# A change to a kernel

A Trainium2 kernel in Tile for eight cores. Each change is traced through the code before it is run; then its result is given, and at the end why.

## The inputs

From the reference program:

~~~python
kernel_name = 'mk_macaron_d1_jaxref_r4_bfa9d4'
~~~

The reference program's inputs, by name, type and shape, before any split over the cores:

~~~text
L0_attn_x: bfloat16 [8, 512, 256]
L0_attn_Wk: bfloat16 [256, 256]
L0_attn_Wq: bfloat16 [256, 256]
L0_attn_Wv: bfloat16 [256, 256]
L0_attn_Wo: bfloat16 [256, 256]
L0_attn_bo: bfloat16 [256]
L0_ffn_gate_w: bfloat16 [8, 256]
L0_ffn_shared_gate: bfloat16 [512, 256]
L0_ffn_shared_up: bfloat16 [512, 256]
L0_ffn_shared_down: bfloat16 [256, 512]
L0_ffn_r_gate: bfloat16 [8, 512, 256]
L0_ffn_r_up: bfloat16 [8, 512, 256]
L0_ffn_r_down: bfloat16 [8, 256, 512]
~~~

## The kernel

This version passes the check below.

~~~python
import concourse.bass as bass
import concourse.tile as tile
from concourse import mybir
from concourse.replica_groups import CoreAddress, get_dma_mask_from_physical, logical_to_physical_core_id
BF = mybir.dt.bfloat16
F16 = mybir.dt.float16
F32 = mybir.dt.float32
ALU = mybir.AluOpType
ACTF = mybir.ActivationFunctionType
AX = mybir.AxisListType
ALL = ("core_a", "core_b", "hbm")
def input_shard_spec():
    return {
        "L0_attn_x": (ALL, None, None),
        "L0_ffn_r_gate": (ALL, None, None),
        "L0_ffn_r_up": (ALL, None, None),
        "L0_ffn_r_down": (ALL, None, None),
    }
def A(t):
    return t[tuple(slice(None) for _ in t.shape)]
def bc(ap, dim, n):
    shape = list(ap.shape)
    shape[dim] = n
    return ap.broadcast_to(shape)
class K:
    def __init__(self, tc, ins, outs):
        self.tc, self.nc, self.ins, self.outs = tc, tc.nc, ins, outs
    def ps(self, shape, dt=F32, tag="ps"):
        self.n += 1
        return self.psum.tile(shape, dt, name=f"{tag}{self.n}", tag=tag)
    def sb(self, shape, dt, name, tag=None):
        return self.sbuf.tile(shape, dt, name=name, tag=tag or name)
    def consts(self):
        nc = self.nc
        sb = self.sb
        import numpy as np
        import ml_dtypes
        p = np.arange(128)
        cols = {}
        cols["idb"] = np.eye(128)
        cols["U"] = (p[:, None] < p[None, :]).astype(float)
        cols["ist"] = (p[:, None] % 64 == np.arange(64)[None]).astype(float)
        cols["i13"] = np.tile(cols["ist"] * 13.0, (1, 4))
        cols["i7"] = -7.0 * cols["ist"]
        cols["pool16"] = (p[:, None] // 8 == np.arange(16)[None]) * 0.125
        half = (p[:, None] // 64 == np.arange(2)[None]).astype(float)
        cols["bones"] = np.repeat(half, 64, axis=1)
        cols["b32"] = np.repeat(half, 16, axis=1)
        def table(cols, npdt, dt, nm, eng):
            data = np.concatenate(list(cols.values()), axis=1).astype(npdt)
            t = sb([data.shape[0], data.shape[1]], dt, nm)
            eng.dma_start(out=t[:], in_=A(nc.inline_tensor(data, name="tab_" + nm)))
            o = 0
            for k, v in cols.items():
                setattr(self, k, t[:, o:o + v.shape[1]])
                o += v.shape[1]
        table({"idb": cols.pop("idb")}, ml_dtypes.bfloat16, BF, "cid", nc.sync)
        def later():
            fc = {}
            fc["sid"] = p[:, None] + 128.0 * np.arange(8)[None]
            fc["rev8"] = np.tile(8.0 - np.arange(8)[None], (128, 4))
            fc["eps"] = np.full((128, 1), 1e-5)
            fc["mask8"] = (p[:, None] // 16 == np.arange(8)[None]).astype(float)
            fc["hm"] = half
            table(fc, np.float32, F32, "cf32", nc.sync)
            self.rev8 = self.rev8.rearrange("p (a b) -> p a b", a=4)
            table(cols, ml_dtypes.bfloat16, BF, "cbf", nc.sync)
            self.i13 = self.i13.rearrange("p (a b) -> p a b", a=4)
            self.bones = self.bones.rearrange("p (a b) -> p a b", a=2)
            self.b32 = self.b32.rearrange("p (a b) -> p a b", a=2)
            hc = {"idh": np.eye(128), "iotas": np.tile(np.arange(1024.0)[None], (128, 1))}
            table(hc, np.float16, F16, "cf16", nc.sync)
            k16 = np.arange(16)
            table({"ind": -np.repeat(np.eye(16), 64, axis=1)}, ml_dtypes.bfloat16, BF, "cind", nc.sync)
            self.ind = self.ind.rearrange("p (a b) -> p a b", a=16)
            table({"dm": -np.repeat(np.eye(8), 128, axis=1)}, ml_dtypes.bfloat16, BF, "cdm", nc.sync)
            self.dm = self.dm.rearrange("p (a b) -> p a b", a=8)
        self.ones = sb([128, 128], BF, "ones")
        nc.vector.memset(self.ones[:], 1.0)
        self.onesh = sb([128, 128], F16, "onesh")
        nc.vector.memset(self.onesh[:], 1.0)
        return later
    def copy(self, eng, out, in_):
        if eng == "a":
            self.nc.scalar.copy(out, in_)
        else:
            self.nc.vector.tensor_copy(out, in_)
    def wpiece(self, pieces, out, nat, tag="ps"):
        nc = self.nc
        for i0 in range(0, len(pieces), 8):
            part = pieces[i0:i0 + 8]
            pt = self.ps([128, 1024], BF, tag)
            for i, (m, a, j) in enumerate(part):
                nc.tensor.transpose(pt[:, i * 128:(i + 1) * 128], nat[m][:, a, j * 128:(j + 1) * 128], self.idb[:])
            n = len(part) * 128
            k = n // 2
            nc.vector.tensor_copy(out[:, i0 * 128:i0 * 128 + k], pt[:, :k])
            nc.scalar.copy(out[:, i0 * 128 + k:i0 * 128 + n], pt[:, k:n])
    def layernorm(self, x, need_lo, nm):
        nc = self.nc
        st = self.sb([128, 4, 6], F32, nm + "st")
        mv = self.sb([128, 4, 2], F32, nm + "mv")
        rs = self.sb([128, 4], F32, nm + "rs")
        ln = self.sb([128, 4], F32, nm + "ln")
        nmr = self.sb([128, 4], F32, nm + "nmr")
        for c in range(4):
            nc.vector.bn_stats(st[:, c, :], x[:, c, :])
        for c in range(4):
            nc.vector.bn_aggr(mv[:, c, :], st[:, c, :])
        nc.scalar.activation(ln[:], mv[:, :, 1], ACTF.Ln, bias=self.eps[:])
        self.last_exp = nc.scalar.activation(rs[:], ln[:], ACTF.Exp, scale=-0.5)
        nc.vector.scalar_tensor_tensor(nmr[:], mv[:, :, 0], -1.0, rs[:], ALU.mult, ALU.mult)
        hi = self.sb([128, 4, 256], BF, nm + "hi")
        if not need_lo:
            for c in range(4):
                if c % 2:
                    nc.scalar.activation(hi[:, c, :], x[:, c, :], ACTF.Identity, scale=rs[:, c:c + 1], bias=nmr[:, c:c + 1])
                else:
                    nc.vector.tensor_scalar(hi[:, c, :], x[:, c, :], mv[:, c, 0:1], rs[:, c:c + 1], ALU.subtract, ALU.mult)
            return hi, None
        xf = self.sb([128, 4, 256], F32, nm + "xf")
        lo = self.sb([128, 4, 256], BF, nm + "lo")
        for c in range(4):
            nc.scalar.activation(hi[:, c, :], x[:, c, :], ACTF.Identity, scale=rs[:, c:c + 1], bias=nmr[:, c:c + 1])
            nc.vector.tensor_scalar(xf[:, c, :], x[:, c, :], mv[:, c, 0:1], rs[:, c:c + 1], ALU.subtract, ALU.mult)
        for c in range(4):
            nc.vector.tensor_sub(lo[:, c, :], xf[:, c, :], hi[:, c, :])
        return hi, lo
    def xtrans(self, xn, out, engs):
        nc = self.nc
        for h in range(2):
            pt = self.ps([128, 512], BF)
            for c in range(4):
                nc.tensor.transpose(pt[:, c * 128:(c + 1) * 128], xn[:, c, h * 128:(h + 1) * 128], self.idb[:])
            self.copy(engs[h], out[:, h, :], pt[:])
    def wg(self, W, h, f):
        return W[0][:, h * 512 + f * 128:h * 512 + (f + 1) * 128]
    def wu(self, W, h, f):
        if f < 2:
            return W[0][:, 1024 + h * 256 + f * 128:1024 + h * 256 + (f + 1) * 128]
        return W[1][:, h * 256 + (f - 2) * 128:h * 256 + (f - 1) * 128]
    def wd(self, W, f):
        return W[1][:, 512 + f * 256:512 + (f + 1) * 256]
    def ffn(self, x, nm, xout, two_phase):
        nc, tc = self.nc, self.tc
        sb, ps = self.sb, self.ps
        PE = mybir.EngineType.PE
        with tc.manual_schedule(engines={PE}):
            hi, lo = self.layernorm(x, True, "f")
            hT = sb([128, 2, 512], BF, "fhT")
            lT = sb([128, 2, 512], BF, "flT")
            self.xtrans(hi, hT, "da")
            self.xtrans(lo, lT, "ad")
            lg = ps([128, 4, 8])
            for c in range(4):
                k = 0
                for src in (hT, lT):
                    for h in range(2):
                        nc.tensor.matmul(lg[:, c, :], src[:, h, c * 128:(c + 1) * 128], self.gwT[:, h, :], start=(k == 0), stop=(k == 3))
                        k += 1
            mx = sb([128, 4], F32, "mx")
            nc.vector.reduce_max(mx[:], lg[:], AX.X)
            eq = sb([128, 4, 8], F32, "eq")
            nc.vector.tensor_tensor(eq[:], lg[:], bc(mx[:].unsqueeze(2), 2, 8), ALU.is_ge)
            nc.vector.tensor_mul(eq[:], eq[:], self.rev8[:])
            mc = sb([128, 4], F32, "mc")
            nc.vector.reduce_max(mc[:], eq[:], AX.X)
            oh = sb([128, 4, 8], BF, "oh")
            nc.vector.tensor_tensor(oh[:], eq[:], bc(mc[:].unsqueeze(2), 2, 8), ALU.is_equal)
            sc = sb([128, 4], F32, "sc")
            ex = nc.scalar.activation(sc[:], mx[:], ACTF.Exp, scale=-1.0)
            with tc.issue_after(ex.ins):
                pre = nc.scalar.preload_act_table_set("silu_and_others")
            self.last_pre = pre
            nc.vector.tensor_scalar(sc[:], sc[:], 1.0, None, ALU.add)
            nc.vector.reciprocal(sc[:], sc[:])
            def shared_gu(f):
                g_, u_ = ps([128, 512]), ps([128, 512])
                for h in range(2):
                    nc.tensor.matmul(g_[:], self.wg(self.shw, h, f), hT[:, h, :], start=(h == 0), stop=(h == 1))
                for h in range(2):
                    nc.tensor.matmul(u_[:], self.wu(self.shw, h, f), hT[:, h, :], start=(h == 0), stop=(h == 1))
                return g_, u_
            sh = sb([128, 4, 512], BF, "sh")
            def shared_act(f, gu):
                sg = self.sbuf2.tile([128, 512], BF, name=f"ssg{f}{nm}", tag="ssg")
                with tc.issue_after(pre.ins):
                    nc.scalar.activation(sg[:], gu[0][:], ACTF.Silu)
                nc.vector.tensor_mul(sh[:, f, :], gu[1][:], sg[:])
            gu0 = shared_gu(0)
            rk = ps([128, 4, 8])
            for c in range(4):
                nc.tensor.matmul(rk[:, c, :], self.U[:], oh[:, c, :], start=True, stop=(c == 0))
                for c2 in range(c):
                    nc.tensor.matmul(rk[:, c, :], self.ones[:], oh[:, c2, :], start=False, stop=(c2 == c - 1))
            t = sb([128, 4, 8], F32, "rkt")
            nc.vector.tensor_mul(t[:], rk[:], oh[:])
            rank = sb([128, 4], F32, "rank")
            nc.vector.reduce_sum(rank[:], t[:], AX.X)
            slot = sb([128, 4], F32, "slot")
            nc.vector.tensor_scalar(slot[:], mc[:], -128.0, 1024.0, ALU.mult, ALU.add)
            nc.vector.tensor_add(slot[:], slot[:], rank[:])
            ov = sb([128, 4], F32, "ov")
            nc.vector.tensor_scalar(ov[:], rank[:], 128.0, None, ALU.is_ge)
            nc.vector.scalar_tensor_tensor(slot[:], ov[:], 4096.0, slot[:], ALU.mult, ALU.add)
            P = sb([128, 4, 1024], BF, "P", tag="big1")
            for c in range(4):
                nc.vector.tensor_scalar(P[:, c, :], self.iotas[:], slot[:, c:c + 1], sc[:, c:c + 1], ALU.is_equal, ALU.mult)
            dg = sb([128, 4, 128], F16, "dg")
            for c in range(4):
                nc.vector.tensor_scalar(dg[:, c, :], self.idh[:], slot[:, c:c + 1], None, ALU.mult)
            ovs = sb([128, 1], F32, "ovs")
            nc.vector.reduce_sum(ovs[:], ov[:], AX.X)
            ovb = sb([128, 1], BF, "ovb")
            nc.vector.tensor_copy(ovb[:], ovs[:])
            shared_act(0, gu0)
            for f in range(1, 4):
                shared_act(f, shared_gu(f))
            srow_p = ps([128, 512])
            for c in range(4):
                nc.tensor.matmul(srow_p[:, c * 128:(c + 1) * 128], self.onesh[:], dg[:, c, :], start=True, stop=True)
            srow = sb([128, 512], F16, "srow")
            nc.scalar.copy(srow[:], srow_p[:])
            ovp = ps([1, 1])
            nc.tensor.matmul(ovp[:], ovb[:], self.ones[:, 0:1], start=True, stop=True)
            ovi = sb([1, 1], mybir.dt.int32, "ovi")
            nc.vector.tensor_copy(ovi[:], ovp[:])
            PT = sb([128, 8, 512], BF, "PT", tag="big2")
            xsT = sb([128, 2, 1024], BF, "xsT")
            for hf in range(2):
                for h in range(2):
                    pp = ps([128, 512])
                    for c in range(4):
                        nc.tensor.matmul(pp[:], hi[:, c, h * 128:(h + 1) * 128], P[:, c, hf * 512:(hf + 1) * 512], start=(c == 0), stop=(c == 3))
                    self.copy("da"[h], xsT[:, h, hf * 512:(hf + 1) * 512], pp[:])
            fin = []
            for c in range(4):
                y_ = ps([128, 256], tag="pv")
                for f in range(4):
                    nc.tensor.matmul(y_[:], sh[:, f, c * 128:(c + 1) * 128], self.wd(self.shw, f), start=(f == 0), stop=False)
                fin.append(y_)
            ye = sb([128, 8, 256], BF, "ye")
            he = sb([128, 8, 512], BF, "he")
            sg = sb([128, 8, 512], BF, "sg")
            def W(e):
                return (self.wall[0][:, e, :], self.wall[1][:, e, :])
            def gu(p_, base, fn, e, fs):
                for i, f in enumerate(fs):
                    for h in range(2):
                        nc.tensor.matmul(p_[:, i * 128:(i + 1) * 128], fn(W(e), h, f), xsT[:, h, e * 128:(e + 1) * 128], start=(h == 0), stop=(h == 1))
            def silu(e, g_):
                with tc.issue_after(pre.ins):
                    nc.scalar.activation(sg[:, e, :], g_[:], ACTF.Silu)
            def down(e):
                y_ = ps([128, 256])
                for f in range(4):
                    nc.tensor.matmul(y_[:], he[:, e, f * 128:(f + 1) * 128], self.wd(W(e), f), start=(f == 0), stop=(f == 3))
                self.copy("a", ye[:, e, :], y_[:])
                nc.vector.tensor_scalar(PT[:, e, :], srow[:], self.sid[:, e:e + 1], None, ALU.is_equal)
            if two_phase:
                for e in range(8):
                    g_ = ps([128, 512])
                    gu(g_, 0, self.wg, e, range(4))
                    silu(e, g_)
                    u_ = ps([128, 256])
                    gu(u_, 0, self.wu, e, range(2))
                    nc.vector.tensor_mul(he[:, e, :256], u_[:], sg[:, e, :256])
                for e in range(9):
                    if e < 8:
                        u_ = ps([128, 256])
                        gu(u_, 0, self.wu, e, range(2, 4))
                        nc.vector.tensor_mul(he[:, e, 256:], u_[:], sg[:, e, 256:])
                    if e:
                        down(e - 1)
            else:
                for e in range(9):
                    if e < 8:
                        g_ = ps([128, 512])
                        gu(g_, 0, self.wg, e, range(4))
                        silu(e, g_)
                        u_ = ps([128, 512])
                        gu(u_, 0, self.wu, e, range(4))
                        nc.vector.tensor_mul(he[:, e, :], u_[:], sg[:, e, :])
                    if e:
                        down(e - 1)
            self.overflow(ovi, ov, oh, sc, hi, x, pre, nm)
            for c in range(4):
                y_ = fin[c]
                for e in range(8):
                    nc.tensor.matmul(y_[:], PT[:, e, c * 128:(c + 1) * 128], ye[:, e, :], start=False, stop=(e == 7))
                nc.vector.scalar_tensor_tensor(xout[:, c, :], y_[:], 0.5, x[:, c, :], ALU.mult, ALU.add)
    def overflow(self, ovi, ov, oh, sc, hi, x, pre, nm):
        nc, tc = self.nc, self.tc
        sb, ps = self.sb, self.ps
        cnt = nc.values_load(ovi[0:1, 0:1], min_val=0, max_val=512)
        with tc.If(cnt > 0):
            xs = sb([128, 4, 256], BF, "ovxs")
            for c in range(4):
                nc.vector.tensor_scalar(xs[:, c, :], hi[:, c, :], sc[:, c:c + 1], None, ALU.mult)
            xT = sb([128, 2, 512], BF, "ovxT")
            self.xtrans(xs, xT, "da")
            m = sb([128, 4, 8], F32, "ovm")
            nc.vector.tensor_tensor(m[:], oh[:], bc(ov[:].unsqueeze(2), 2, 8), ALU.mult)
            nc.vector.tensor_scalar(m[:], m[:], 0.5, None, ALU.mult)
            for e in range(8):
                W = (self.wall[0][:, e, :], self.wall[1][:, e, :])
                h_ = sb([128, 4, 512], BF, "ovh", tag="xsT")
                for f in range(4):
                    g_, u_ = ps([128, 512]), ps([128, 512])
                    for h in range(2):
                        nc.tensor.matmul(g_[:], self.wg(W, h, f), xT[:, h, :], start=(h == 0), stop=(h == 1))
                    for h in range(2):
                        nc.tensor.matmul(u_[:], self.wu(W, h, f), xT[:, h, :], start=(h == 0), stop=(h == 1))
                    s_ = sb([128, 512], BF, "ovs_")
                    nc.scalar.activation(s_[:], g_[:], ACTF.Silu)
                    nc.vector.tensor_mul(h_[:, f, :], u_[:], s_[:])
                for c in range(4):
                    y_ = ps([128, 256])
                    for f in range(4):
                        nc.tensor.matmul(y_[:], h_[:, f, c * 128:(c + 1) * 128], self.wd(W, f), start=(f == 0), stop=(f == 3))
                    nc.vector.scalar_tensor_tensor(x[:, c, :], y_[:], m[:, c, e:e + 1], x[:, c, :], ALU.mult, ALU.add)
    def attn(self, x1, x2):
        nc = self.nc
        sb, ps = self.sb, self.ps
        xn, _ = self.layernorm(x1, False, "a")
        xlp = ps([128, 2, 64])
        for h in range(2):
            for c in range(4):
                nc.tensor.matmul(xlp[:, h, c * 16:(c + 1) * 16], xn[:, c, h * 128:(h + 1) * 128], self.pool16[:], start=True, stop=True)
        xlT = sb([128, 2, 64], BF, "xlT")
        nc.vector.tensor_copy(xlT[:], xlp[:])
        qlp = ps([128, 2, 64])
        klp = ps([128, 2, 64])
        for dst, w in ((qlp, self.wq), (klp, self.wk)):
            for d in range(2):
                for h in range(2):
                    nc.tensor.matmul(dst[:, d, :], w[:, h, d * 128:(d + 1) * 128], xlT[:, h, :], start=(h == 0), stop=(h == 1))
        klT = sb([128, 2, 64], BF, "klT")
        nc.scalar.copy(klT[:], klp[:])
        qlT = sb([128, 2, 64], BF, "qlT")
        nc.scalar.mul(qlT[:], qlp[:], 0.25)
        QLF = sb([128, 2, 8, 64], BF, "QLF")
        KLF = sb([128, 2, 8, 64], BF, "KLF")
        for d in range(2):
            nc.vector.tensor_tensor(QLF[:, d], bc(qlT[:, d, :].unsqueeze(1), 1, 8), bc(self.mask8[:].unsqueeze(2), 2, 64), ALU.mult)
        for d in range(2):
            nc.gpsimd.tensor_tensor(KLF[:, d], bc(klT[:, d, :].unsqueeze(1), 1, 8), bc(self.mask8[:].unsqueeze(2), 2, 64), ALU.mult)
        X, XT, z, y = [], [], [], []
        for d in range(2):
            l2 = ps([128, 4, 64], tag="pv")
            for g in range(4):
                nc.tensor.matmul(l2[:, g, :], QLF[:, d, 2 * g:2 * g + 2, :], klT[:, d, :], start=True, stop=True)
            m2 = sb([128, 4], F32, f"m2{d}")
            nc.vector.reduce_max(m2[:], l2[:], AX.X)
            s = sb([128, 4, 64], F32, f"s2{d}")
            nc.vector.tensor_tensor(s[:], l2[:], bc(m2[:].unsqueeze(2), 2, 64), ALU.subtract)
            nc.scalar.activation(s[:], s[:], ACTF.Exp)
            r2 = sb([128, 4], F32, f"r2{d}")
            nc.vector.reduce_sum(r2[:], s[:], AX.X)
            nc.vector.reciprocal(r2[:], r2[:])
            Xd = sb([128, 4, 64], BF, f"X{d}")
            nc.vector.tensor_tensor(Xd[:], s[:], bc(r2[:].unsqueeze(2), 2, 64), ALU.mult)
            cs = ps([128, 4, 64], tag="pv")
            nc.tensor.matmul(cs[:], self.bones[:], Xd[:], start=True, stop=True)
            cm = sb([128, 4], F32, f"cm{d}")
            nc.vector.reduce_max(cm[:], cs[:], AX.X)
            nc.vector.reciprocal(cm[:], cm[:])
            xt = ps([128, 4, 64], BF, tag="pv")
            for g in range(4):
                for par in range(2):
                    r = slice(par * 64, par * 64 + 64)
                    nc.tensor.transpose(xt[r, g, :], Xd[r, g, :], self.idb[r, r])
            XTd = sb([128, 4, 64], BF, f"XT{d}")
            nc.scalar.copy(XTd[:], xt[:])
            zd = sb([128, 4, 64], BF, f"z{d}_i")
            yd = sb([128, 4, 64], BF, f"y{d}_i")
            cmb = bc(cm[:].unsqueeze(2), 2, 64)
            nc.vector.tensor_tensor(zd[:], xt[:], cmb, ALU.mult)
            nc.vector.tensor_tensor(yd[:], Xd[:], cmb, ALU.mult)
            X.append(Xd); XT.append(XTd); z.append(zd); y.append(yd)
        def mm(out, pairs):
            for g in range(4):
                for par in range(2):
                    r = slice(par * 64, par * 64 + 64)
                    for i, (l, rr) in enumerate(pairs):
                        lh = l[r, g, :] if len(l.shape) == 3 else l[r, :]
                        nc.tensor.matmul(out[r, g, :], lh, rr[r, g, :], start=(i == 0), stop=(i == len(pairs) - 1))
        def tl(nm, it, d):
            return self.sbuf2.tile([128, 4, 64], BF, name=f"{nm}{d}_{it}", tag=f"{nm}{d}")
        for it in range(6):
            for d in range(2):
                ap = ps([128, 4, 64], tag="pv")
                mm(ap, [(XT[d], z[d])])
                A = tl("A", it, d)
                nc.scalar.copy(A[:], ap[:])
                H = tl("H", it, d)
                nc.vector.scalar_tensor_tensor(H[:], ap[:], -15.0, self.i13[:], ALU.mult, ALU.add)
                a2p = ps([128, 4, 64], tag="pv")
                vtp = ps([128, 4, 64], tag="pv")
                mm(a2p, [(A, A)])
                mm(vtp, [(A, y[d]), (self.i7, y[d])])
                A2 = tl("A2", it, d)
                VT = tl("VT", it, d)
                nc.scalar.copy(A2[:], a2p[:])
                nc.vector.tensor_scalar(VT[:], vtp[:], -1.0, None, ALU.mult)
                zp = ps([128, 4, 64], tag="pv")
                yp = ps([128, 4, 64], tag="pv")
                mm(zp, [(y[d], H), (VT, A2)])
                mm(yp, [(H, y[d]), (A2, VT)])
                zn, yn = tl("z", it, d), tl("y", it, d)
                nc.scalar.mul(zn[:], zp[:], 0.25)
                nc.vector.tensor_scalar(yn[:], yp[:], 0.25, None, ALU.mult)
                z[d], y[d] = zn, yn
        xnT = sb([128, 2, 512], BF, "fhT")
        self.xtrans(xn, xnT, "da")
        qT = sb([128, 2, 512], BF, "qT")
        kT = sb([128, 2, 512], BF, "kT")
        v = sb([128, 4, 8, 33], BF, "v")
        nc.gpsimd.memset(v[:, :, :, 32:33], 1.0)
        for d in range(2):
            for dst, w, i in ((kT, self.wk, 0), (qT, self.wq, 1)):
                p_ = ps([128, 512])
                for h in range(2):
                    nc.tensor.matmul(p_[:], w[:, h, d * 128:(d + 1) * 128], xnT[:, h, :], start=(h == 0), stop=(h == 1))
                if i == 0:
                    nc.vector.tensor_copy(dst[:, d, :], p_[:])
                else:
                    nc.scalar.mul(dst[:, d, :], p_[:], 0.25)
        for c in range(4):
            p_ = ps([128, 8, 32])
            for h in range(2):
                nc.tensor.matmul(p_[:], xnT[:, h, c * 128:(c + 1) * 128], self.wv[:, h, :], start=(h == 0), stop=(h == 1))
            nc.vector.tensor_copy(v[:, c, :, 0:32], p_[:])
        m3 = sb([128, 8], BF, "m3")
        for d in range(2):
            for g in range(4):
                p_ = ps([128, 512])
                nc.tensor.matmul(p_[:], QLF[:, d, 2 * g:2 * g + 2, :], kT[:, d, :], start=True, stop=True)
                nc.vector.reduce_max(m3[:, d * 4 + g:d * 4 + g + 1], p_[:], AX.X)
        m3t_p = ps([8, 128], BF)
        nc.tensor.transpose(m3t_p[:], m3[:], self.idb[:])
        D3 = sb([8, 8, 128], BF, "D3")
        nc.vector.tensor_tensor(D3[:], self.dm[:], bc(m3t_p[:].unsqueeze(1), 1, 8), ALU.mult)
        E3 = sb([128, 4, 2, 512], BF, "E3", tag="big1")
        for c in range(4):
            for d in range(2):
                p_ = ps([128, 512])
                nc.tensor.matmul(p_[:], kT[:, d, c * 128:(c + 1) * 128], QLF[:, d], start=True, stop=False)
                nc.tensor.matmul(p_[:], self.ones[0:8, :], D3[:, d * 4:(d + 1) * 4, :], start=False, stop=True)
                nc.scalar.activation(E3[:, c, d, :], p_[:], ACTF.Exp)
        wp = ps([128, 8, 33])
        for p in range(8):
            for c in range(4):
                nc.tensor.matmul(wp[:, p, :], E3[:, c, p // 4, (p % 4) * 128:(p % 4) * 128 + 128], v[:, c, p, :], start=(c == 0), stop=(c == 3))
        rw = sb([128, 8, 1], F32, "rw")
        nc.vector.reciprocal(rw[:], wp[:, :, 32:33])
        Wst = sb([128, 8, 16], BF, "Wst")
        for par in range(2):
            r = slice(par * 64, par * 64 + 64)
            nc.vector.tensor_tensor(Wst[r], wp[r, :, par * 16:par * 16 + 16], bc(rw[r], 2, 16), ALU.mult)
        m1 = sb([128, 4, 16], BF, "m1")
        for c in range(4):
            for d in range(2):
                p_ = ps([128, 8, 64])
                nc.tensor.matmul(p_[:], qT[:, d, c * 128:(c + 1) * 128], KLF[:, d], start=True, stop=True)
                nc.vector.reduce_max(m1[:, c, d * 8:(d + 1) * 8], p_[:], AX.X)
        m1t_p = ps([16, 512], BF)
        for c in range(4):
            nc.tensor.transpose(m1t_p[:, c * 128:(c + 1) * 128], m1[:, c, :], self.idb[:])
        m1T = sb([16, 512], BF, "m1T")
        nc.vector.tensor_copy(m1T[:], m1t_p[:])
        E1 = sb([128, 8, 512], BF, "E1", tag="big2")
        rden = sb([128, 2, 512], F32, "rden", tag="ye")
        for d in range(2):
            for g in range(4):
                p_ = ps([128, 512])
                nc.tensor.matmul(p_[:], KLF[:, d, 2 * g:2 * g + 2, :], qT[:, d, :], start=True, stop=False)
                nc.tensor.matmul(p_[:], self.ind[:, 2 * (d * 4 + g):2 * (d * 4 + g) + 2, :], m1T[:], start=False, stop=True)
                nc.scalar.activation(E1[:, d * 4 + g, :], p_[:], ACTF.Exp)
            dn = ps([128, 512])
            for g in range(4):
                nc.tensor.matmul(dn[g * 32:(g + 1) * 32, :], self.b32[:], E1[:, d * 4 + g, :], start=True, stop=True)
            nc.vector.reciprocal(rden[:, d, :], dn[:])
        mp = ps([128, 8, 16])
        for p in range(8):
            for par in range(2):
                r = slice(par * 64, par * 64 + 64)
                nc.tensor.matmul(mp[r, p, :], y[p // 4][r, p % 4, :], Wst[r, p, :], start=True, stop=True)
        Mb = sb([128, 8, 2, 16], BF, "Mb")
        for par in range(2):
            nc.vector.tensor_scalar(Mb[:, :, par, :], mp[:], self.hm[:, par:par + 1], None, ALU.mult)
        oT = sb([128, 2, 512], BF, "oT")
        for d in range(2):
            nm_ = ps([128, 512])
            for g in range(4):
                nc.tensor.matmul(nm_[g * 32:(g + 1) * 32, :], Mb[:, d * 4 + g], E1[:, d * 4 + g, :], start=True, stop=True)
            nc.vector.tensor_mul(oT[:, d, :], nm_[:], rden[:, d, :])
        for c in range(4):
            p_ = ps([128, 256])
            nc.tensor.matmul(p_[:], self.ones[0:1, :], self.bo[:], start=True, stop=False)
            for d in range(2):
                nc.tensor.matmul(p_[:], oT[:, d, c * 128:(c + 1) * 128], self.wo[:, d, :], start=False, stop=(d == 1))
            nc.vector.tensor_add(x2[:, c, :], p_[:], x1[:, c, :])
    def run(self):
        tc, nc, ins = self.tc, self.nc, self.ins
        self.n = 0
        groups = [list(range(8))]
        with tc.sbuf_pool(name="sbuf", bufs=1) as self.sbuf, tc.sbuf_pool(name="sbuf2", bufs=2) as self.sbuf2, \
                tc.psum_pool(name="psum", bufs=4) as self.psum:
            sb = self.sb
            later = self.consts()
            own, shn = {}, {}
            every = sb([128, 8, 4, 256], BF, "every")
            nc.gpsimd.memset(every[:, 6:8], 0.0)
            def load(d, pre, k, a, eng, key):
                i = ("gate", "up", "down").index(k) + (3 if d is shn else 0)
                d[k] = every[:, i].rearrange("p c f -> p (c f)").rearrange("p (a f) -> p a f", a=a)
                eng.dma_start(out=d[k], in_=A(ins[key]).flatten().rearrange("(a p f) -> p a f", a=a, p=128))
            load(own, "own", "gate", 4, nc.scalar, "L0_ffn_r_gate")
            load(own, "own", "up", 4, nc.sync, "L0_ffn_r_up")
            x = sb([128, 4, 256], BF, "x")
            nc.scalar.dma_start(out=x[:], in_=A(ins["L0_attn_x"]).flatten().rearrange("(c p f) -> p c f", c=4, p=128))
            load(own, "own", "down", 2, nc.scalar, "L0_ffn_r_down")
            gw = sb([8, 256], BF, "gw")
            nc.sync.dma_start(out=gw[:], in_=ins["L0_ffn_gate_w"][:, :])
            later()
            load(shn, "shn", "gate", 4, nc.sync, "L0_ffn_shared_gate")
            load(shn, "shn", "up", 4, nc.scalar, "L0_ffn_shared_up")
            load(shn, "shn", "down", 2, nc.sync, "L0_ffn_shared_down")
            for k in ("q", "k", "v", "o"):
                t = sb([128, 2, 256], BF, "w" + k)
                setattr(self, "w" + k, t)
                nc.sync.dma_start(out=t[:], in_=A(ins["L0_attn_W" + k]).flatten().rearrange("(a p f) -> p a f", a=2, p=128))
            self.bo = sb([1, 256], BF, "bo")
            nc.sync.dma_start(out=self.bo[:], in_=A(ins["L0_attn_bo"]).unsqueeze(0))
            nc.scalar.preload_act_table_set("natural_log_exp_and_others")
            wown = [sb([128, 1536], BF, f"wown{i}") for i in range(2)]
            self.wall = [sb([128, 8, 1536], BF, f"wall{i}") for i in range(2)]
            self.shw = [sb([128, 1536], BF, f"shw{i}") for i in range(2)]
            pa = [("gate", a, j) for j in range(2) for a in range(4)] + [("up", a, j) for j in range(2) for a in range(2)]
            pb = [("up", a, j) for j in range(2) for a in range(2, 4)] + [("down", a, j) for j in range(4) for a in range(2)]
            PE = mybir.EngineType.PE
            with tc.manual_schedule(engines={PE}):
                self.wpiece(pa, wown[0], own)
                self.wpiece(pb, wown[1], own)
                with tc.collective(replica_groups=groups, shared_outs=[self.wall[0][:], self.wall[1][:]], sems=2) as cc:
                    for i in range(2):
                        cc.remote_dma_broadcast_einops(self.wall[i][:], wown[i][:], remote_sem=cc.sems[i], repeat="R p f -> S p R f")
                    for i in range(2):
                        cc.wait_inc(cc.sems[i], 16, acquire=[self.wall[i][:]])
                gp = self.ps([128, 2, 8], BF)
                self.gwT = sb([128, 2, 8], BF, "gwT")
                for h in range(2):
                    nc.tensor.transpose(gp[:, h, :], gw[:, h * 128:(h + 1) * 128], self.idb[0:8, 0:8])
                nc.vector.tensor_copy(self.gwT[:], gp[:])
                self.wpiece(pa, self.shw[0], shn, "pv")
                self.wpiece(pb, self.shw[1], shn, "pv")
            x1 = sb([128, 4, 256], F32, "x1")
            x2 = sb([128, 4, 256], F32, "x2")
            xo = sb([128, 4, 256], BF, "xo")
            self.ffn(x, "f1", x1, True)
            self.attn(x1, x2)
            self.ffn(x2, "f2", xo, False)
            self.send(every, xo, groups)
    def send(self, every, xo, groups):
        tc, nc = self.tc, self.nc
        out = self.outs[0]
        with tc.collective(replica_groups=groups, shared_outs=[every[:]], sems=4) as cc:
            for arm in tc.SwitchCoreId([mybir.EngineType.Pool]):
                r = arm.logical % 8
                base = arm.logical - r
                if r == 0:
                    n = 0
                    for s in range(1, 8):
                        n += bin(self.route(arm, s, 0)[2]).count("1")
                    for c in range(4):
                        cc.wait_inc(cc.sems[c], n, acquire=[every[:, :, c, :]])
                    cc.wait_entry_barrier(synchronizes=[every[:]])
                else:
                    pid, rid, mask = self.route(arm, r, 0)
                    for c in range(4):
                        cc.remote_dma(every[:, r, c, :], xo[:, c, :], remote_sem=cc.sems[c], pid=pid, routing_id=rid, dma_engine_mask=mask)
        for c in range(4):
            nc.scalar.dma_start(out=out[0, c * 128:(c + 1) * 128, :], in_=xo[:, c, :])
            nc.sync.dma_start(out=out[1:8, c * 128:(c + 1) * 128, :].rearrange("r p f -> p r f"), in_=every[:, 1:8, c, :])
    def route(self, arm, src, dst):
        base = arm.logical - arm.logical % 8
        a = logical_to_physical_core_id(base + src, arm.node_id_4)
        b = logical_to_physical_core_id(base + dst, arm.node_id_4)
        to = CoreAddress.from_physical(b)
        return to.pnc, to.rid, get_dma_mask_from_physical(a, b)
def kernel(tc, ins, outs):
    K(tc, ins, outs).run()
~~~

## The check

Each version is built for the chip and then run in the instruction-level simulator with its race detector on. The run must end, and the outputs must be finite and agree with the reference within bounds. A version can fail by a data race, a semaphore race, a deadlock, NaN or inf, wrong values, a read of memory that it has not written, or a refusal by the build. The simulator fills memory that was never written with NaN and refuses most reads of bytes that still belong to an earlier tile. Tile gives a tile its slot at its first write; tiles of one tag take their slots in the order in which the code first writes them, while other ready work may be reordered; a deadlock over slots is found when the kernel is built.

## Change 1, to the kernel above

~~~diff
--- before.py
+++ after.py
@@ -59,7 +59,6 @@
             fc = {}
             fc["sid"] = p[:, None] + 128.0 * np.arange(8)[None]
             fc["rev8"] = np.tile(8.0 - np.arange(8)[None], (128, 4))
-            fc["eps"] = np.full((128, 1), 1e-5)
             fc["mask8"] = (p[:, None] // 16 == np.arange(8)[None]).astype(float)
             fc["hm"] = half
             table(fc, np.float32, F32, "cf32", nc.sync)
@@ -75,6 +74,8 @@
             self.ind = self.ind.rearrange("p (a b) -> p a b", a=16)
             table({"dm": -np.repeat(np.eye(8), 128, axis=1)}, ml_dtypes.bfloat16, BF, "cdm", nc.sync)
             self.dm = self.dm.rearrange("p (a b) -> p a b", a=8)
+        self.eps = sb([128, 1], F32, "eps")
+        nc.vector.memset(self.eps[:], 1e-5)
         self.ones = sb([128, 128], BF, "ones")
         nc.vector.memset(self.ones[:], 1.0)
         self.onesh = sb([128, 128], F16, "onesh")
@@ -96,7 +97,7 @@
             k = n // 2
             nc.vector.tensor_copy(out[:, i0 * 128:i0 * 128 + k], pt[:, :k])
             nc.scalar.copy(out[:, i0 * 128 + k:i0 * 128 + n], pt[:, k:n])
-    def layernorm(self, x, need_lo, nm):
+    def layernorm(self, x, nm, engs):
         nc = self.nc
         st = self.sb([128, 4, 6], F32, nm + "st")
         mv = self.sb([128, 4, 2], F32, nm + "mv")
@@ -108,24 +109,79 @@
         for c in range(4):
             nc.vector.bn_aggr(mv[:, c, :], st[:, c, :])
         nc.scalar.activation(ln[:], mv[:, :, 1], ACTF.Ln, bias=self.eps[:])
-        self.last_exp = nc.scalar.activation(rs[:], ln[:], ACTF.Exp, scale=-0.5)
-        nc.vector.scalar_tensor_tensor(nmr[:], mv[:, :, 0], -1.0, rs[:], ALU.mult, ALU.mult)
+        nc.scalar.activation(rs[:], ln[:], ACTF.Exp, scale=-0.5)
+        if "a" in engs:
+            nc.vector.scalar_tensor_tensor(nmr[:], mv[:, :, 0], -1.0, rs[:], ALU.mult, ALU.mult)
         hi = self.sb([128, 4, 256], BF, nm + "hi")
-        if not need_lo:
-            for c in range(4):
-                if c % 2:
-                    nc.scalar.activation(hi[:, c, :], x[:, c, :], ACTF.Identity, scale=rs[:, c:c + 1], bias=nmr[:, c:c + 1])
-                else:
-                    nc.vector.tensor_scalar(hi[:, c, :], x[:, c, :], mv[:, c, 0:1], rs[:, c:c + 1], ALU.subtract, ALU.mult)
-            return hi, None
-        xf = self.sb([128, 4, 256], F32, nm + "xf")
-        lo = self.sb([128, 4, 256], BF, nm + "lo")
-        for c in range(4):
-            nc.scalar.activation(hi[:, c, :], x[:, c, :], ACTF.Identity, scale=rs[:, c:c + 1], bias=nmr[:, c:c + 1])
-            nc.vector.tensor_scalar(xf[:, c, :], x[:, c, :], mv[:, c, 0:1], rs[:, c:c + 1], ALU.subtract, ALU.mult)
-        for c in range(4):
-            nc.vector.tensor_sub(lo[:, c, :], xf[:, c, :], hi[:, c, :])
+        for c in range(4):
+            if engs[c] == "a":
+                nc.scalar.activation(hi[:, c, :], x[:, c, :], ACTF.Identity, scale=rs[:, c:c + 1], bias=nmr[:, c:c + 1])
+            else:
+                nc.vector.tensor_scalar(hi[:, c, :], x[:, c, :], mv[:, c, 0:1], rs[:, c:c + 1], ALU.subtract, ALU.mult)
+        return hi, rs
+    def split(self, src, nm, shape):
+        hi, lo = self.sb(shape, BF, nm + "_h"), self.sb(shape, BF, nm + "_l")
+        self.nc.vector.tensor_copy(A(hi), src)
+        self.nc.vector.tensor_tensor(A(lo), src, A(hi), ALU.subtract)
         return hi, lo
+    def gate_weights(self, gw):
+        nc, sb = self.nc, self.sb
+        sm = sb([8, 1], F32, "gsm")
+        nc.vector.reduce_sum(sm[:], gw[:], AX.X)
+        nc.vector.tensor_scalar(sm[:], sm[:], 1.0 / 256, None, ALU.mult)
+        gc = sb([8, 256], F32, "gc")
+        nc.vector.tensor_scalar(gc[:], gw[:], sm[:], None, ALU.subtract)
+        parts = self.split(gc[:], "gc", [8, 256])
+        gp = self.ps([128, 2, 2, 8], BF)
+        self.gwT = sb([128, 2, 2, 8], BF, "gwT")
+        for k in range(2):
+            for h in range(2):
+                nc.tensor.transpose(gp[:, k, h, :], parts[k][:, h * 128:(h + 1) * 128], self.idb[0:8, 0:8])
+        nc.vector.tensor_copy(self.gwT[:], gp[:])
+    def logits1(self, xT):
+        lg = self.ps([128, 4, 8])
+        for c in range(4):
+            for k in range(4):
+                self.nc.tensor.matmul(lg[:, c, :], xT[:, k % 2, c * 128:(c + 1) * 128], self.gwT[:, k // 2, k % 2, :], start=(k == 0), stop=(k == 3))
+        return lg
+    def wo_gate(self):
+        nc, sb = self.nc, self.sb
+        tp = self.ps([128, 2, 256], BF)
+        for h in range(2):
+            for d in range(2):
+                nc.tensor.transpose(tp[:, h, d * 128:(d + 1) * 128], self.wo[:, d, h * 128:(h + 1) * 128], self.idb[:])
+        woT = sb([128, 2, 256], BF, "woT")
+        nc.scalar.copy(woT[:], tp[:])
+        bp = self.ps([128, 2], BF)
+        for h in range(2):
+            nc.tensor.transpose(bp[:, h:h + 1], self.bo[:, h * 128:(h + 1) * 128], self.idb[0:1, 0:1])
+        boT = sb([128, 2], BF, "boT")
+        nc.vector.tensor_copy(boT[:], bp[:])
+        gp = self.ps([128, 2, 8])
+        for d in range(2):
+            for k in range(4):
+                nc.tensor.matmul(gp[:, d, :], woT[:, k % 2, d * 128:(d + 1) * 128], self.gwT[:, k // 2, k % 2, :], start=(k == 0), stop=(k == 3))
+        self.wog = self.split(gp[:], "wog", [128, 2, 8])
+        gb = self.ps([1, 8])
+        for k in range(4):
+            nc.tensor.matmul(gb[:], boT[:, k % 2:k % 2 + 1], self.gwT[:, k // 2, k % 2, :], start=(k == 0), stop=(k == 3))
+        self.bog = self.split(gb[:], "bog", [1, 8])
+    def x1_split(self, x1):
+        hi, lo = self.split(x1[:], "x1", [128, 4, 256])
+        self.x1T = [self.sb([128, 2, 512], BF, "x1hT"), self.sb([128, 2, 512], BF, "x1lT")]
+        self.xtrans(hi, self.x1T[0], "aa")
+        self.xtrans(lo, self.x1T[1], "aa")
+    def logits2(self, oT):
+        lg = self.ps([128, 4, 8])
+        nc = self.nc
+        for c in range(4):
+            t = slice(c * 128, (c + 1) * 128)
+            terms = [(self.x1T[i][:, h, t], self.gwT[:, k, h, :]) for i, k in ((0, 0), (0, 1), (1, 0)) for h in range(2)]
+            terms += [(self.ones[0:1, :], b[:]) for b in self.bog]
+            terms += [(oT[:, d, t], w[:, d, :]) for w in self.wog for d in range(2)]
+            for i, (l, r) in enumerate(terms):
+                nc.tensor.matmul(lg[:, c, :], l, r, start=(i == 0), stop=(i == len(terms) - 1))
+        return lg
     def xtrans(self, xn, out, engs):
         nc = self.nc
         for h in range(2):
@@ -141,23 +197,13 @@
         return W[1][:, h * 256 + (f - 2) * 128:h * 256 + (f - 1) * 128]
     def wd(self, W, f):
         return W[1][:, 512 + f * 256:512 + (f + 1) * 256]
-    def ffn(self, x, nm, xout, two_phase):
+    def ffn(self, x, nm, xout, two_phase, logits, engs):
         nc, tc = self.nc, self.tc
         sb, ps = self.sb, self.ps
         PE = mybir.EngineType.PE
         with tc.manual_schedule(engines={PE}):
-            hi, lo = self.layernorm(x, True, "f")
-            hT = sb([128, 2, 512], BF, "fhT")
-            lT = sb([128, 2, 512], BF, "flT")
-            self.xtrans(hi, hT, "da")
-            self.xtrans(lo, lT, "ad")
-            lg = ps([128, 4, 8])
-            for c in range(4):
-                k = 0
-                for src in (hT, lT):
-                    for h in range(2):
-                        nc.tensor.matmul(lg[:, c, :], src[:, h, c * 128:(c + 1) * 128], self.gwT[:, h, :], start=(k == 0), stop=(k == 3))
-                        k += 1
+            lg = logits()
+            hi, rs = self.layernorm(x, "f", engs)
             mx = sb([128, 4], F32, "mx")
             nc.vector.reduce_max(mx[:], lg[:], AX.X)
             eq = sb([128, 4, 8], F32, "eq")
@@ -168,12 +214,17 @@
             oh = sb([128, 4, 8], BF, "oh")
             nc.vector.tensor_tensor(oh[:], eq[:], bc(mc[:].unsqueeze(2), 2, 8), ALU.is_equal)
             sc = sb([128, 4], F32, "sc")
-            ex = nc.scalar.activation(sc[:], mx[:], ACTF.Exp, scale=-1.0)
+            nc.vector.tensor_tensor(sc[:], mx[:], rs[:], ALU.mult)
+            ex = nc.scalar.activation(sc[:], sc[:], ACTF.Exp, scale=-1.0)
             with tc.issue_after(ex.ins):
                 pre = nc.scalar.preload_act_table_set("silu_and_others")
             self.last_pre = pre
             nc.vector.tensor_scalar(sc[:], sc[:], 1.0, None, ALU.add)
             nc.vector.reciprocal(sc[:], sc[:])
+            if two_phase:
+                self.shared_weights()
+            hT = sb([128, 2, 512], BF, "fhT")
+            self.xtrans(hi, hT, "da")
             def shared_gu(f):
                 g_, u_ = ps([128, 512]), ps([128, 512])
                 for h in range(2):
@@ -284,6 +335,8 @@
                     if e:
                         down(e - 1)
             self.overflow(ovi, ov, oh, sc, hi, x, pre, nm)
+            if two_phase:
+                nc.scalar.preload_act_table_set("natural_log_exp_and_others")
             for c in range(4):
                 y_ = fin[c]
                 for e in range(8):
@@ -302,8 +355,10 @@
             m = sb([128, 4, 8], F32, "ovm")
             nc.vector.tensor_tensor(m[:], oh[:], bc(ov[:].unsqueeze(2), 2, 8), ALU.mult)
             nc.vector.tensor_scalar(m[:], m[:], 0.5, None, ALU.mult)
-            for e in range(8):
-                W = (self.wall[0][:, e, :], self.wall[1][:, e, :])
+            with tc.For_i(0, 8) as e:
+                W = [w[:, bass.ds(e, 1), :].rearrange("p a f -> p (a f)") for w in self.wall]
+                me = sb([128, 4, 1], F32, "ovme")
+                nc.vector.tensor_copy(me[:], m[:, :, bass.ds(e, 1)])
                 h_ = sb([128, 4, 512], BF, "ovh", tag="xsT")
                 for f in range(4):
                     g_, u_ = ps([128, 512]), ps([128, 512])
@@ -318,11 +373,13 @@
                     y_ = ps([128, 256])
                     for f in range(4):
                         nc.tensor.matmul(y_[:], h_[:, f, c * 128:(c + 1) * 128], self.wd(W, f), start=(f == 0), stop=(f == 3))
-                    nc.vector.scalar_tensor_tensor(x[:, c, :], y_[:], m[:, c, e:e + 1], x[:, c, :], ALU.mult, ALU.add)
+                    nc.vector.scalar_tensor_tensor(x[:, c, :], y_[:], me[:, c, :], x[:, c, :], ALU.mult, ALU.add)
     def attn(self, x1, x2):
         nc = self.nc
         sb, ps = self.sb, self.ps
-        xn, _ = self.layernorm(x1, False, "a")
+        xn, _ = self.layernorm(x1, "a", "dada")
+        self.x1_split(x1)
+        self.wo_gate()
         xlp = ps([128, 2, 64])
         for h in range(2):
             for c in range(4):
@@ -501,6 +558,7 @@
             for d in range(2):
                 nc.tensor.matmul(p_[:], oT[:, d, c * 128:(c + 1) * 128], self.wo[:, d, :], start=False, stop=(d == 1))
             nc.vector.tensor_add(x2[:, c, :], p_[:], x1[:, c, :])
+        return oT
     def run(self):
         tc, nc, ins = self.tc, self.nc, self.ins
         self.n = 0
@@ -516,17 +574,17 @@
                 i = ("gate", "up", "down").index(k) + (3 if d is shn else 0)
                 d[k] = every[:, i].rearrange("p c f -> p (c f)").rearrange("p (a f) -> p a f", a=a)
                 eng.dma_start(out=d[k], in_=A(ins[key]).flatten().rearrange("(a p f) -> p a f", a=a, p=128))
+            gw = sb([8, 256], BF, "gw")
             load(own, "own", "gate", 4, nc.scalar, "L0_ffn_r_gate")
+            nc.sync.dma_start(out=gw[:], in_=ins["L0_ffn_gate_w"][:, :])
+            x = sb([128, 4, 256], BF, "x")
+            nc.sync.dma_start(out=x[:], in_=A(ins["L0_attn_x"]).flatten().rearrange("(c p f) -> p c f", c=4, p=128))
             load(own, "own", "up", 4, nc.sync, "L0_ffn_r_up")
-            x = sb([128, 4, 256], BF, "x")
-            nc.scalar.dma_start(out=x[:], in_=A(ins["L0_attn_x"]).flatten().rearrange("(c p f) -> p c f", c=4, p=128))
             load(own, "own", "down", 2, nc.scalar, "L0_ffn_r_down")
-            gw = sb([8, 256], BF, "gw")
-            nc.sync.dma_start(out=gw[:], in_=ins["L0_ffn_gate_w"][:, :])
             later()
-            load(shn, "shn", "gate", 4, nc.sync, "L0_ffn_shared_gate")
-            load(shn, "shn", "up", 4, nc.scalar, "L0_ffn_shared_up")
-            load(shn, "shn", "down", 2, nc.sync, "L0_ffn_shared_down")
+            load(shn, "shn", "gate", 4, nc.scalar, "L0_ffn_shared_gate")
+            load(shn, "shn", "up", 4, nc.sync, "L0_ffn_shared_up")
+            load(shn, "shn", "down", 2, nc.scalar, "L0_ffn_shared_down")
             for k in ("q", "k", "v", "o"):
                 t = sb([128, 2, 256], BF, "w" + k)
                 setattr(self, "w" + k, t)
@@ -548,19 +606,19 @@
                         cc.remote_dma_broadcast_einops(self.wall[i][:], wown[i][:], remote_sem=cc.sems[i], repeat="R p f -> S p R f")
                     for i in range(2):
                         cc.wait_inc(cc.sems[i], 16, acquire=[self.wall[i][:]])
-                gp = self.ps([128, 2, 8], BF)
-                self.gwT = sb([128, 2, 8], BF, "gwT")
-                for h in range(2):
-                    nc.tensor.transpose(gp[:, h, :], gw[:, h * 128:(h + 1) * 128], self.idb[0:8, 0:8])
-                nc.vector.tensor_copy(self.gwT[:], gp[:])
+                xT = sb([128, 2, 512], BF, "xT")
+                self.xtrans(x, xT, "da")
+                self.gate_weights(gw)
+            def shared_weights():
                 self.wpiece(pa, self.shw[0], shn, "pv")
                 self.wpiece(pb, self.shw[1], shn, "pv")
+            self.shared_weights = shared_weights
             x1 = sb([128, 4, 256], F32, "x1")
             x2 = sb([128, 4, 256], F32, "x2")
             xo = sb([128, 4, 256], BF, "xo")
-            self.ffn(x, "f1", x1, True)
-            self.attn(x1, x2)
-            self.ffn(x2, "f2", xo, False)
+            self.ffn(x, "f1", x1, True, lambda: self.logits1(xT), "dddd")
+            oT = self.attn(x1, x2)
+            self.ffn(x2, "f2", xo, False, lambda: self.logits2(oT), "dada")
             self.send(every, xo, groups)
     def send(self, every, xo, groups):
         tc, nc = self.tc, self.nc
~~~

### Trace

1. The hunks in order.
- `eps` leaves table `cf32` and becomes its own [128,1] F32 tile, filled by a VectorE memset.
- `layernorm` loses `xf` and `lo`, and takes an engine string.
- New methods: `split`, `gate_weights` (`gsm`, `gc`, `gc_h`, `gc_l`, wider `gwT`), `logits1`, `wo_gate` (`woT`, `boT`, `wog`, `bog`), `x1_split` (`x1_h`, `x1_l`, `x1hT`, `x1lT`) and `logits2`. Their PSUM tiles use tag `ps`.
- `ffn` computes logits before the layernorm, drops `flT`, scales `mx` by `rs`, and calls `shared_weights` when `two_phase` is set.
- An ACT table preload is added after the first overflow.
- The overflow loop becomes `tc.For_i(0, 8)` with `bass.ds(e, 1)` and `ovme`.
- `attn` calls the new helpers and returns `oT`.
- `run` reorders loads and adds `xT` (tag `xT`).

2. Does the algebra survive? LN(x)·g equals rs·(x·(g−mean g)). `gate_weights` subtracts the row sum times 1/256. Since rs is positive, the argmax is unchanged, and `sc = mx*rs` restores the sigmoid argument. In `logits1`, k=0..3 uses halves 0,1,0,1 with parts hi,hi,lo,lo; the input is already bf16. This closes by the formula.

3. Does `logits2` match x2·gc? x2 is x1 + oT·wo + bo. `woT[:, h, d*128:...]` is the transpose of `wo[:, d, h*128:...]`, so the output half is on partitions, and `gp[:, d, :]` has input half d on partitions. There are 6 terms for x1, 2 for bo and 4 for oT, making 12 matmuls per c. Start falls at i=0 and stop at i=11. Groups c=0..3 follow one another in one bank under the manual PE order. The shapes fit.

4. Are the new operands legal? `split(gp[:], ...)` gives VectorE one PSUM input and one SBUF input, within its limit of one PSUM tensor. In `gate_weights`, `sm[:]` is [8,1] F32 and gc is [8,256]; the transposes write 8 bf16 elements at 16-byte steps, an even count on aligned words. These are legal.

5. Does the `bo` transpose land properly? `nc.tensor.transpose(bp[:, h:h + 1], ...)` writes one 2-byte element per partition. The Trainium skill, on PSUM, states that such a transpose writes a whole 4-byte word and pairs a lone element with zero, at whichever half the address says. For h=0, bytes 0-1 hold data and 2-3 hold zero. For h=1, bytes 2-3 hold data and 0-1 become zero. `boT[:, 0]` would then be zero, so the first half of bo·gc is lost. Whether that moves values depends on bo, whose contents are not printed, and on the simulator modelling the pair. A possible wrong-value fault stays open.

6. Do the dynamic slices in overflow hold? For e=0, 4 and 7 the wall slice begins at 0, 6144 and 10752 elements and is 1536 wide, ending at 12288 for e=7. `me` copies m[:, :, e] into four values. `ovh` shares `xsT`, both 4096 bytes; xsT's last reader is a `gu` matmul issued earlier. The four `fin` tiles hold tag `pv`, while the loop uses `ps`. No slot cycle appears.

7. Are the moved reads written first? The shn pieces are loaded into `every[:, 3:6]` before `shared_weights` reads them, and the later send declares `every` as shared. `xT` comes from x before overflow alters x. `fnmr` is unwritten in the first ffn but also unread there. These close.

8. Does SBUF hold the new tiles? Growth is large, so the bytes are added per partition, with tiles padded to 32 bytes. The usable amount by the Trainium skill, on SBUF, is 224 KiB less 16 KiB of descriptor scratch, which is 212992.
- Constants: cid 256, cf32 224, cbf 688×2=1376, cf16 2304, cind 2048, cdm 2048, eps 32, ones 256, onesh 256. Total 8800.
- Run: every 16384, gw 512, x 2048, four w 4096, bo 512, wown 6144, wall 49152, shw 6144, xT 2048, gsm/gc/gc_h/gc_l/gwT 2144, x1+x2 8192, xo 2048. Sum 99424; running 108224.
- Ffn: stats 224, fhi 2048, small gate tiles 288, fhT 2048, sh 4096, ssg 2×1024, rkt/rank/slot/ov 224, big1 8192, dg 1024, ovs/ovb/ovi 96, srow 1024, big2 8192, xsT 4096, ye 4096, he 8192, sg 8192. Sum 54080; running 162304.
- Overflow: ovxs 2048, ovxT 2048, ovm 128, ovme 32, ovs_ 1024. Sum 5280; running 167584.
- Attention, first part: stats 224, ahi 2048, x1_h/x1_l 4096, x1hT/x1lT 4096, woT 1024, boT/wog/bog 160, xlT/klT/qlT 768, QLF/KLF 4096. Sum 16512; running 184096.
- Per d: m2, r2 and cm 96, s 1024, X, XT, z_i and y_i 2048, hence 3168×2=6336; running 190432.
- sbuf2 tags A, H, A2, VT, z, y: 6×2×2×512=12288; running 202720.
- qT/kT 4096, v 2112, m3 32, D3 2048, rw 32, Wst 256, m1 128, m1T 1024, Mb 512, oT 2048. Sum 12288; running 215008.

9. Does the same count fit the passing version? Additions are xT 2048, gate tiles 2112 net, x1 tiles 8192, woT 1024, boT/wog/bog 160, eps 32 and ovme 32: 13600. Removals are fxf 4096, flo 2048 and flT 2048: 8192. Net growth is 5408, so the earlier total is 209600, below 212992 by 3392. The count agrees with a version that builds.

10. Could sharing or padding save the new total? It is 2016 bytes over. `rden` already sits in `ye`, E3 in `big1`, E1 in `big2`, and `ovh` in `xsT`. The new names carry distinct tags, and both pools stay open for the whole of `run`. Padding on some dozens of small tiles is worth under about 1.5 KiB even if counted generously, so the overrun survives its removal.

11. Ranking: the space overrun is met while building and does not depend on schedule or data. The odd-count transpose in step 5 is second and could only show later as wrong values. The forecast is that allocation does not fit the two SBUF pools and the build refuses; the residual doubt is the exact usable limit.

Verdict before the run: the build refuses it (chance of passing: 10 in 100).

### Result

The version was refused by the build.

~~~text
ValueError: Not enough space for pool "sbuf2" with 14 kb per partition, max_allocated=0 in MemoryType.SB. There was 11.875 kb per partition left
Pool allocated at kernel.py:640
~~~

## Trying a fix

Steps 8 and 10 found this overrun. `sbuf2` asks for 14 kb, 12288 plus 2048 bytes of `ssg`, and 11.875 kb remain: 2176 bytes short, against step 8's 2016. The short-lived `x1_h` and `x1_l`, 2048 bytes each, can use `he` and `sg`, idle during attention.

~~~diff
--- before.py
+++ after.py
@@ -120,6 +120,6 @@
                 nc.vector.tensor_scalar(hi[:, c, :], x[:, c, :], mv[:, c, 0:1], rs[:, c:c + 1], ALU.subtract, ALU.mult)
         return hi, rs
-    def split(self, src, nm, shape):
-        hi, lo = self.sb(shape, BF, nm + "_h"), self.sb(shape, BF, nm + "_l")
+    def split(self, src, nm, shape, tags=(None, None)):
+        hi, lo = self.sb(shape, BF, nm + "_h", tags[0]), self.sb(shape, BF, nm + "_l", tags[1])
         self.nc.vector.tensor_copy(A(hi), src)
         self.nc.vector.tensor_tensor(A(lo), src, A(hi), ALU.subtract)
@@ -168,5 +168,5 @@
         self.bog = self.split(gb[:], "bog", [1, 8])
     def x1_split(self, x1):
-        hi, lo = self.split(x1[:], "x1", [128, 4, 256])
+        hi, lo = self.split(x1[:], "x1", [128, 4, 256], ("he", "sg"))
         self.x1T = [self.sb([128, 2, 512], BF, "x1hT"), self.sb([128, 2, 512], BF, "x1lT")]
         self.xtrans(hi, self.x1T[0], "aa")
~~~

The patch frees 4096 bytes, so 15.875 kb remain for the 14 kb pool. `x1` already depends on the first `he` and `sg`, and the second ones come after `logits2`, which needs the transposes of `x1_h` and `x1_l`; no slot cycle arises. The hidden risks are step 5's one-column transposes, which can zero `boT[:, 0]`, and the untried dynamic loop inside the `If`. Chance of passing: 66 in 100.

The patched version stopped with an error in the simulator.

~~~text
concourse.bass_interp.WorkerFailure: Worker process crashed during simulation: 1 (exit code 1), 2 (exit code 1), 3 (exit code 1), 4 (exit code 1), 5 (exit code 1), 6 (exit code 1), 7 (exit code 1), 8 (exit code 1)
Worker 1 raised ValueError: Offset 1 is not aligned to 4
(The other workers' errors are in this exception's `raised`, and on stderr.)
~~~

### A second try, on top of the first

The first fault is gone: both pools fit, and the simulator now meets another fault it hid. "Offset 1 is not aligned to 4" names no instruction. Likely it is the transpose that step 5 flagged: for h=1, `bp[:, h:h + 1]` starts at bf16 element 1, 2 bytes into a word. PSUM takes such transposes as whole words, so that write would also lose `bp[:, 0]`. Change 1 added the line in `wo_gate`. A repair has to give each half an aligned place and avoid one-element bf16 transposes; a matmul with a one does both, exactly, in F32. The message could also fit `m[:, :, bass.ds(e, 1)]`, which starts at element 1 for e=1, if overflow ran; no printed line settles that, so `ovm` is laid out expert-major and starts at 4e.

~~~diff
--- before.py
+++ after.py
@@ -153,9 +153,9 @@
         woT = sb([128, 2, 256], BF, "woT")
         nc.scalar.copy(woT[:], tp[:])
-        bp = self.ps([128, 2], BF)
+        bp = self.ps([128, 2, 4])
         for h in range(2):
-            nc.tensor.transpose(bp[:, h:h + 1], self.bo[:, h * 128:(h + 1) * 128], self.idb[0:1, 0:1])
-        boT = sb([128, 2], BF, "boT")
-        nc.vector.tensor_copy(boT[:], bp[:])
+            nc.tensor.matmul(bp[:, h, 0:1], self.bo[:, h * 128:(h + 1) * 128], self.ones[0:1, 0:1], start=True, stop=True)
+        boT = sb([128, 2, 4], BF, "boT")
+        nc.vector.tensor_copy(boT[:, :, 0:1], bp[:, :, 0:1])
         gp = self.ps([128, 2, 8])
         for d in range(2):
@@ -165,5 +165,5 @@
         gb = self.ps([1, 8])
         for k in range(4):
-            nc.tensor.matmul(gb[:], boT[:, k % 2:k % 2 + 1], self.gwT[:, k // 2, k % 2, :], start=(k == 0), stop=(k == 3))
+            nc.tensor.matmul(gb[:], boT[:, k % 2, 0:1], self.gwT[:, k // 2, k % 2, :], start=(k == 0), stop=(k == 3))
         self.bog = self.split(gb[:], "bog", [1, 8])
     def x1_split(self, x1):
@@ -353,11 +353,11 @@
             xT = sb([128, 2, 512], BF, "ovxT")
             self.xtrans(xs, xT, "da")
-            m = sb([128, 4, 8], F32, "ovm")
-            nc.vector.tensor_tensor(m[:], oh[:], bc(ov[:].unsqueeze(2), 2, 8), ALU.mult)
+            m = sb([128, 8, 4], F32, "ovm")
+            nc.vector.tensor_tensor(m[:].rearrange("p e c -> p c e"), oh[:], bc(ov[:].unsqueeze(2), 2, 8), ALU.mult)
             nc.vector.tensor_scalar(m[:], m[:], 0.5, None, ALU.mult)
             with tc.For_i(0, 8) as e:
                 W = [w[:, bass.ds(e, 1), :].rearrange("p a f -> p (a f)") for w in self.wall]
-                me = sb([128, 4, 1], F32, "ovme")
-                nc.vector.tensor_copy(me[:], m[:, :, bass.ds(e, 1)])
+                me = sb([128, 1, 4], F32, "ovme")
+                nc.vector.tensor_copy(me[:], m[:, bass.ds(e, 1), :])
                 h_ = sb([128, 4, 512], BF, "ovh", tag="xsT")
                 for f in range(4):
@@ -374,5 +374,5 @@
                     for f in range(4):
                         nc.tensor.matmul(y_[:], h_[:, f, c * 128:(c + 1) * 128], self.wd(W, f), start=(f == 0), stop=(f == 3))
-                    nc.vector.scalar_tensor_tensor(x[:, c, :], y_[:], me[:, c, :], x[:, c, :], ALU.mult, ALU.add)
+                    nc.vector.scalar_tensor_tensor(x[:, c, :], y_[:], me[:, 0, c:c + 1], x[:, c, :], ALU.mult, ALU.add)
     def attn(self, x1, x2):
         nc = self.nc
~~~

The halves of `bo` now start at elements 0 and 4 in both tiles, and each lone F32 output fills its word, so neither half is lost. The second `start` clears only bits, so the first half keeps its data. The `ovm` slice starts at 4e with the same values. SBUF use is unchanged, since `boT` stays within its 32 bytes. Open risks are an unnamed other source of the message and wrong values in the new gate logits. Chance of passing: 73 in 100.

The patched version passed the check.

The run confirms that both pools fit and that the alignment error is gone; on a chip, nothing was run. The patch cures both faults and gives up no overlap that the printed lines show. Which hunk removed the error is not shown: the `ovm` layout was a guess that no run tested alone. "A repair has to" "avoid one-element bf16 transposes" is too strong: one in its own aligned word loses nothing.

## Why change 1 failed

Each new tag of the `sbuf` pool holds its own bytes for the whole of `run`, and `sbuf2` must fit in what is left. The message shows the second half; the first half agrees with the first patch, which reused two tags and let both pools fit. Before the change 5408 fewer bytes were in use, which left 3232 spare.

A second fault lay behind it. By the Trainium skill's page on PSUM, a transpose of 2-byte elements writes a whole 4-byte word and pairs a lone element with zero, so two lone elements must not share a word. The passing kernel transposed only even counts on aligned words. That this is what the simulator refused is likely, not shown.

On a chip. The build refuses this version, so no program exists and nothing reaches a chip.

The trace in hindsight. The forecast was right. Step 8 decided it, and step 9's 13600, 8192 and 5408 recount exactly. Step 10's "It is 2016 bytes over" is false: the message gives 14336−12160 = 2176. Step 9's room of 3392 bytes before the change is too large by the same 160: 5408−2176 = 3232. The message does not print the total limit, so it does not show whether the 160 bytes lie in the limit or in the sum. Step 10's padding bound of "about 1.5 KiB" was a guess. Step 11 ranked step 5's transpose second and held that it "could only show later as wrong values"; once the pools fitted, the simulator stopped with an alignment error instead. If the transpose is its source, as is likely, that "only" is false.

To carry over. When a change adds new single-use tags to a nearly full SBUF, add up both pools in bytes, and check whether the new tiles could sit in tags whose earlier tiles are already finished. Carry on past the first fault: where a transpose writes 1- or 2-byte elements into PSUM, let its pairs fill aligned words, and let a lone or odd last element share its word with nothing that must be kept.
